# DLRM interaction tower: per-sample Gram blocks by column tiles, 16-column folds, and the placement of the later layers

A Trainium2 kernel in raw Bass, reviewed for correctness before it was run.

## The reference

~~~python
import numpy as np
import jax
import jax.numpy as jnp
def _softmax(x, axis=-1):
    return jax.nn.softmax(x, axis=axis)
def _gelu(x):
    return jax.nn.gelu(x, approximate=True)
def _silu(x):
    return jax.nn.silu(x)
def _sigmoid(x):
    return jax.nn.sigmoid(x)
def _layernorm(x, axis=-1, eps=1e-05):
    m = jnp.mean(x, axis=axis, keepdims=True)
    v = jnp.var(x, axis=axis, keepdims=True)
    return (x - m) / jnp.sqrt(v + eps)
def _scatter_add(tgt, idx, src, axis=0):
    return tgt.at[idx].add(src)
def _segment_sum(src, seg, n):
    return jax.ops.segment_sum(src, seg, n)
kernel_name = 'mk_dlrm_tower_d1_rec_r8_85b26d'
def setup_inputs(seed: int=0):
    np.random.seed(seed)
    _w = jnp.asarray
    def _rec_inputs():
        import jax
        import jax.numpy as jnp
        _tk = jax.random.key(seed)
        dense_ctx = jax.random.normal(jax.random.fold_in(_tk, 190), (2048, 16), jnp.float32)
        ids = jnp.stack([jax.random.randint(jax.random.fold_in(_tk, 200 + f), (2048,), 0, v, jnp.int32) for f, v in enumerate([1250, 1250, 12500, 12500, 1000, 1250, 12500, 1000, 1000, 12500, 1250, 1250, 1250, 1000, 1250, 1250, 1000, 1250, 1000, 1250, 1250, 12500, 1250, 12500, 1250, 12500, 1250, 12500, 1250, 1000, 1000, 1000])], axis=1)
        tbl_0 = 0.05 * jax.random.normal(jax.random.fold_in(_tk, 500 + 0), (1250, 256), jnp.float32)
        tbl_1 = 0.05 * jax.random.normal(jax.random.fold_in(_tk, 500 + 1), (1250, 256), jnp.float32)
        tbl_2 = 0.05 * jax.random.normal(jax.random.fold_in(_tk, 500 + 2), (12500, 256), jnp.float32)
        tbl_3 = 0.05 * jax.random.normal(jax.random.fold_in(_tk, 500 + 3), (12500, 256), jnp.float32)
        tbl_4 = 0.05 * jax.random.normal(jax.random.fold_in(_tk, 500 + 4), (1000, 256), jnp.float32)
        tbl_5 = 0.05 * jax.random.normal(jax.random.fold_in(_tk, 500 + 5), (1250, 256), jnp.float32)
        tbl_6 = 0.05 * jax.random.normal(jax.random.fold_in(_tk, 500 + 6), (12500, 256), jnp.float32)
        tbl_7 = 0.05 * jax.random.normal(jax.random.fold_in(_tk, 500 + 7), (1000, 256), jnp.float32)
        tbl_8 = 0.05 * jax.random.normal(jax.random.fold_in(_tk, 500 + 8), (1000, 256), jnp.float32)
        tbl_9 = 0.05 * jax.random.normal(jax.random.fold_in(_tk, 500 + 9), (12500, 256), jnp.float32)
        tbl_10 = 0.05 * jax.random.normal(jax.random.fold_in(_tk, 500 + 10), (1250, 256), jnp.float32)
        tbl_11 = 0.05 * jax.random.normal(jax.random.fold_in(_tk, 500 + 11), (1250, 256), jnp.float32)
        tbl_12 = 0.05 * jax.random.normal(jax.random.fold_in(_tk, 500 + 12), (1250, 256), jnp.float32)
        tbl_13 = 0.05 * jax.random.normal(jax.random.fold_in(_tk, 500 + 13), (1000, 256), jnp.float32)
        tbl_14 = 0.05 * jax.random.normal(jax.random.fold_in(_tk, 500 + 14), (1250, 256), jnp.float32)
        tbl_15 = 0.05 * jax.random.normal(jax.random.fold_in(_tk, 500 + 15), (1250, 256), jnp.float32)
        tbl_16 = 0.05 * jax.random.normal(jax.random.fold_in(_tk, 500 + 16), (1000, 256), jnp.float32)
        tbl_17 = 0.05 * jax.random.normal(jax.random.fold_in(_tk, 500 + 17), (1250, 256), jnp.float32)
        tbl_18 = 0.05 * jax.random.normal(jax.random.fold_in(_tk, 500 + 18), (1000, 256), jnp.float32)
        tbl_19 = 0.05 * jax.random.normal(jax.random.fold_in(_tk, 500 + 19), (1250, 256), jnp.float32)
        tbl_20 = 0.05 * jax.random.normal(jax.random.fold_in(_tk, 500 + 20), (1250, 256), jnp.float32)
        tbl_21 = 0.05 * jax.random.normal(jax.random.fold_in(_tk, 500 + 21), (12500, 256), jnp.float32)
        tbl_22 = 0.05 * jax.random.normal(jax.random.fold_in(_tk, 500 + 22), (1250, 256), jnp.float32)
        tbl_23 = 0.05 * jax.random.normal(jax.random.fold_in(_tk, 500 + 23), (12500, 256), jnp.float32)
        tbl_24 = 0.05 * jax.random.normal(jax.random.fold_in(_tk, 500 + 24), (1250, 256), jnp.float32)
        tbl_25 = 0.05 * jax.random.normal(jax.random.fold_in(_tk, 500 + 25), (12500, 256), jnp.float32)
        tbl_26 = 0.05 * jax.random.normal(jax.random.fold_in(_tk, 500 + 26), (1250, 256), jnp.float32)
        tbl_27 = 0.05 * jax.random.normal(jax.random.fold_in(_tk, 500 + 27), (12500, 256), jnp.float32)
        tbl_28 = 0.05 * jax.random.normal(jax.random.fold_in(_tk, 500 + 28), (1250, 256), jnp.float32)
        tbl_29 = 0.05 * jax.random.normal(jax.random.fold_in(_tk, 500 + 29), (1000, 256), jnp.float32)
        tbl_30 = 0.05 * jax.random.normal(jax.random.fold_in(_tk, 500 + 30), (1000, 256), jnp.float32)
        tbl_31 = 0.05 * jax.random.normal(jax.random.fold_in(_tk, 500 + 31), (1000, 256), jnp.float32)
        _rk = jax.random.fold_in(_tk, 7)
        W_top1 = 0.0441942 * jax.random.normal(jax.random.fold_in(_tk, 801), (512, 512), jnp.float32)
        W_top2 = 0.0441942 * jax.random.normal(jax.random.fold_in(_tk, 802), (512, 256), jnp.float32)
        W_top3 = 0.0625 * jax.random.normal(jax.random.fold_in(_tk, 803), (256, 1), jnp.float32)
        b_top1 = jnp.zeros((512,), jnp.float32)
        b_top2 = jnp.zeros((256,), jnp.float32)
        return (dense_ctx, ids, tbl_0, tbl_1, tbl_2, tbl_3, tbl_4, tbl_5, tbl_6, tbl_7, tbl_8, tbl_9, tbl_10, tbl_11, tbl_12, tbl_13, tbl_14, tbl_15, tbl_16, tbl_17, tbl_18, tbl_19, tbl_20, tbl_21, tbl_22, tbl_23, tbl_24, tbl_25, tbl_26, tbl_27, tbl_28, tbl_29, tbl_30, tbl_31, W_top1, b_top1, W_top2, b_top2, W_top3)
    dense_ctx, ids, tbl_0, tbl_1, tbl_2, tbl_3, tbl_4, tbl_5, tbl_6, tbl_7, tbl_8, tbl_9, tbl_10, tbl_11, tbl_12, tbl_13, tbl_14, tbl_15, tbl_16, tbl_17, tbl_18, tbl_19, tbl_20, tbl_21, tbl_22, tbl_23, tbl_24, tbl_25, tbl_26, tbl_27, tbl_28, tbl_29, tbl_30, tbl_31, W_top1, b_top1, W_top2, b_top2, W_top3 = _rec_inputs()
    def _L0_rec_setup():
        import jax, jax.numpy as jnp
        import numpy as np
        B, N, D = (1024, 32, 256)
        key = jax.random.key(seed)
        x = jax.random.normal(key, (B, N, D), dtype=jnp.float32)
        return {'x': x}
    _L0_rec_all = _L0_rec_setup()
    _L0_rec_in = {k: v for k, v in _L0_rec_all.items() if k in ()}
    del _L0_rec_all
    return {'dense_ctx': dense_ctx, 'ids': ids, 'tbl_0': tbl_0, 'tbl_1': tbl_1, 'tbl_2': tbl_2, 'tbl_3': tbl_3, 'tbl_4': tbl_4, 'tbl_5': tbl_5, 'tbl_6': tbl_6, 'tbl_7': tbl_7, 'tbl_8': tbl_8, 'tbl_9': tbl_9, 'tbl_10': tbl_10, 'tbl_11': tbl_11, 'tbl_12': tbl_12, 'tbl_13': tbl_13, 'tbl_14': tbl_14, 'tbl_15': tbl_15, 'tbl_16': tbl_16, 'tbl_17': tbl_17, 'tbl_18': tbl_18, 'tbl_19': tbl_19, 'tbl_20': tbl_20, 'tbl_21': tbl_21, 'tbl_22': tbl_22, 'tbl_23': tbl_23, 'tbl_24': tbl_24, 'tbl_25': tbl_25, 'tbl_26': tbl_26, 'tbl_27': tbl_27, 'tbl_28': tbl_28, 'tbl_29': tbl_29, 'tbl_30': tbl_30, 'tbl_31': tbl_31, 'W_top1': W_top1, 'b_top1': b_top1, 'W_top2': W_top2, 'b_top2': b_top2, 'W_top3': W_top3}
def reference(dense_ctx, ids, tbl_0, tbl_1, tbl_2, tbl_3, tbl_4, tbl_5, tbl_6, tbl_7, tbl_8, tbl_9, tbl_10, tbl_11, tbl_12, tbl_13, tbl_14, tbl_15, tbl_16, tbl_17, tbl_18, tbl_19, tbl_20, tbl_21, tbl_22, tbl_23, tbl_24, tbl_25, tbl_26, tbl_27, tbl_28, tbl_29, tbl_30, tbl_31, W_top1, b_top1, W_top2, b_top2, W_top3):
    import jax
    import jax.numpy as jnp
    def _L0_rec_ref(x):
        import jax, jax.numpy as jnp
        import numpy as np
        B, N, D = (1024, 32, 256)
        b, n, d = x.shape
        iu, ju = jnp.triu_indices(n, k=1)
        dots = jnp.einsum('bnd,bmd->bnm', x, x)
        return dots[:, iu, ju]
    e = jnp.stack([tbl_0[ids[:, 0]], tbl_1[ids[:, 1]], tbl_2[ids[:, 2]], tbl_3[ids[:, 3]], tbl_4[ids[:, 4]], tbl_5[ids[:, 5]], tbl_6[ids[:, 6]], tbl_7[ids[:, 7]], tbl_8[ids[:, 8]], tbl_9[ids[:, 9]], tbl_10[ids[:, 10]], tbl_11[ids[:, 11]], tbl_12[ids[:, 12]], tbl_13[ids[:, 13]], tbl_14[ids[:, 14]], tbl_15[ids[:, 15]], tbl_16[ids[:, 16]], tbl_17[ids[:, 17]], tbl_18[ids[:, 18]], tbl_19[ids[:, 19]], tbl_20[ids[:, 20]], tbl_21[ids[:, 21]], tbl_22[ids[:, 22]], tbl_23[ids[:, 23]], tbl_24[ids[:, 24]], tbl_25[ids[:, 25]], tbl_26[ids[:, 26]], tbl_27[ids[:, 27]], tbl_28[ids[:, 28]], tbl_29[ids[:, 29]], tbl_30[ids[:, 30]], tbl_31[ids[:, 31]]], axis=1)
    z = _L0_rec_ref(e)
    z = z.reshape(z.shape[0], -1)
    h = jnp.concatenate([z, dense_ctx], axis=1)
    h = jnp.maximum(h @ W_top1 + b_top1, 0.0)
    h = jnp.maximum(h @ W_top2 + b_top2, 0.0)
    y = h @ W_top3
    return y
_drawn_inputs = setup_inputs
def setup_inputs(seed=0):
    import zlib
    import numpy as np
    out = dict(_drawn_inputs(seed))
    spreads = {'b_top1': (0.0, 0.1), 'b_top2': (0.0, 0.1)}
    factors = {}
    for name, (base, spread) in spreads.items():
        noise = np.random.default_rng([zlib.crc32(name.encode()), seed]).standard_normal(out[name].shape)
        drawn = base * np.exp(spread * noise) if base else spread * noise
        out[name] = jnp.asarray(drawn.astype(out[name].dtype))
    for name, factor in factors.items():
        out[name] = (out[name] * factor).astype(out[name].dtype)
    return out
~~~

## The kernel before

This version passed the check below.

~~~python
from contextlib import ExitStack
import concourse.bass as bass
from concourse import mybir
F32 = mybir.dt.float32
U32 = mybir.dt.uint32
ALU = mybir.AluOpType
ACT = mybir.ActivationFunctionType
P = 128
N_FIELDS = 32
QUAD = P // N_FIELDS
def dlrm_tower(nc, index_t, base_t, dense_t, table, w1_t, b1_t, w2, b2_t, w3_t, out):
    NQ = index_t.shape[1]
    D = table.shape[1]
    ND = dense_t.shape[1]
    H1, H2 = w2.shape
    HALVES = D // P
    UQ, FQ, TQ = 2, 8, P // QUAD
    UNITS, TILES = NQ // UQ, NQ // TQ
    UPF, FPT = FQ // UQ, TQ // FQ
    UPT = UPF * FPT
    M1C, M2C = H1 // P, H2 // P
    KC = N_FIELDS // QUAD
    ROWS, COLS = 16, 6
    EARLY = 16
    assert HALVES == 2 and ND <= N_FIELDS and UNITS % ROWS == 0
    with ExitStack() as ctx:
        def sb(name, shape, dt=F32):
            return ctx.enter_context(nc.sbuf_tensor(name, shape, dt))
        def pb(name, shape):
            return ctx.enter_context(nc.psum_tensor(name, shape, F32))
        def sem(name):
            return ctx.enter_context(nc.semaphore(name))
        raw = sb("raw", [P, NQ], U32)
        base = sb("base", [P, 1], U32)
        index = sb("index", [P, NQ], U32)
        rows = [sb(f"rows{r}", [P, UQ, D]) for r in range(ROWS)]
        cols = [sb(f"cols{r}", [P, HALVES, UQ, P]) for r in range(COLS)]
        pairs = [sb(f"pairs{p}", [P, KC, P]) for p in range(2)]
        hidden1 = sb("hidden1", [P, M1C, P])
        hidden2 = sb("hidden2", [P, M2C, P])
        score = sb("score", [1, TILES, P])
        w1_sb = sb("w1_sb", [P, KC, H1])
        w2_sb = sb("w2_sb", [P, M1C, H2])
        w3_sb = sb("w3_sb", [P, M2C])
        b1_sb = sb("b1_sb", [P, M1C])
        b2_sb = sb("b2_sb", [P, M2C])
        identity = sb("identity", [P, P])
        ps_turn = [pb(f"ps_turn{k}", [P, HALVES, UQ, P]) for k in range(2)]
        ps_gram = [pb(f"ps_gram{k}", [P, FQ, P]) for k in range(2)]
        ps_l1 = pb("ps_l1", [P, M1C, P])
        ps_l23 = pb("ps_l23", [P, 512])
        index_loaded = [sem(f"index_loaded{i}") for i in range(2)]
        index_ready = sem("index_ready")
        gathered = [sem(f"gathered{r}") for r in range(ROWS)]
        transposed, cols_ready = sem("transposed"), sem("cols_ready")
        gram_done, pairs_ready = sem("gram_done"), sem("pairs_ready")
        pairs_zeroed = sem("pairs_zeroed")
        dense_loaded = [sem(f"dense_loaded{p}") for p in range(2)]
        identity_zeroed, identity_ready = sem("identity_zeroed"), sem("identity_ready")
        w1_loaded, w_loaded = sem("w1_loaded"), sem("w_loaded")
        l1_done, hidden1_ready = sem("l1_done"), sem("hidden1_ready")
        l2_done, hidden2_ready = sem("l2_done"), sem("hidden2_ready")
        l3_done, score_ready = sem("l3_done"), sem("score_ready")
        stored = sem("stored")
        block = ctx.enter_context(nc.Block())
        @block.sync
        def _(sp):
            sp.dma_start(base[:, :], base_t).then_inc(index_loaded[0], 16)
            sp.dma_start(raw[:, 0:EARLY], index_t[:, 0:EARLY]).then_inc(index_loaded[0], 16)
            sp.dma_start(raw[:, EARLY:NQ], index_t[:, EARLY:NQ]).then_inc(index_loaded[1], 16)
            def load_dense(n):
                sp.dma_start(pairs[n % 2][0:ND, 0, :], dense_t[n]).then_inc(dense_loaded[n % 2], 16)
            sp.wait_ge(pairs_zeroed, 2)
            load_dense(0)
            load_dense(1)
            sp.dma_start(b1_sb[:, :], b1_t).then_inc(w_loaded, 16)
            sp.dma_start(b2_sb[:, :], b2_t).then_inc(w_loaded, 16)
            sp.dma_start(w3_sb[:, :], w3_t).then_inc(w_loaded, 16)
            sp.dma_start(w1_sb[:, :, :], w1_t).then_inc(w1_loaded, 16)
            sp.dma_start(w2_sb[:, :, :], w2.rearrange("(m p) n -> p m n", p=P)).then_inc(w_loaded, 16)
            for n in range(TILES):
                if n + 2 < TILES:
                    sp.wait_ge(l1_done, n + 1)
                    load_dense(n + 2)
                sp.wait_ge(score_ready, n + 1)
                sp.dma_start(out[n:n + 1, :], score[:, n, :]).then_inc(stored, 16)
            sp.wait_ge(stored, 16 * TILES)
        @block.gpsimd
        def _(pool):
            pool.memset(identity[:, :], 0.0).then_inc(identity_zeroed, 1)
            pool.wait_ge(identity_zeroed, 1)
            pool.affine_select(out=identity[:, :], in_=identity[:, :], compare_op=ALU.not_equal, fill=1.0,
                               base=0, pattern=[[-1, P]], channel_multiplier=1).then_inc(identity_ready, 1)
            pool.wait_ge(index_ready, 1)
            for u in range(UNITS):
                if UQ * u == EARLY:
                    pool.wait_ge(index_ready, 2)
                if u >= ROWS:
                    pool.wait_ge(transposed, u - ROWS + 1)
                for k in range(UQ):
                    q = UQ * u + k
                    pool.indirect_dma_start(
                        out=rows[u % ROWS][:, k, :], out_offset=None, in_=table,
                        in_offset=bass.IndirectOffsetOnAxis(ap=index[:, q:q + 1], axis=0),
                    ).then_inc(gathered[u % ROWS], 16)
        @block.tensor
        def _(pe):
            def transposes(u):
                pe.wait_ge(gathered[u % ROWS], 16 * UQ * (u // ROWS + 1))
                if u >= 2:
                    pe.wait_ge(cols_ready, u - 1)
                for h in range(HALVES):
                    for k in range(UQ):
                        last = pe.transpose(ps_turn[u % 2][:, h, k, :],
                                            rows[u % ROWS][:, k, h * P:(h + 1) * P], identity[:, :])
                last.then_inc(transposed, 1)
            def gram(u):
                f = u // UPF
                pe.wait_ge(cols_ready, u + 1)
                if u % UPF == 0 and f >= 2:
                    pe.wait_ge(pairs_ready, f - 1)
                for k in range(UQ):
                    for h in range(HALVES):
                        x = cols[u % COLS][:, h, k, :]
                        last = pe.matmul(ps_gram[f % 2][:, UQ * (u % UPF) + k, :], x, x,
                                         start=(h == 0), stop=(h == HALVES - 1))
                last.then_inc(gram_done, 1)
            def layer1(n):
                pe.wait_ge(pairs_ready, FPT * (n + 1))
                pe.wait_ge(dense_loaded[n % 2], 16 * (n // 2 + 1))
                if n == 0:
                    pe.wait_ge(w1_loaded, 16)
                else:
                    pe.wait_ge(hidden1_ready, n)
                for m in range(M1C):
                    for c in range(KC):
                        last = pe.matmul(ps_l1[:, m, :], w1_sb[:, c, m * P:(m + 1) * P], pairs[n % 2][:, c, :],
                                         start=(c == 0), stop=(c == KC - 1))
                last.then_inc(l1_done, 1)
            def layer2(n):
                pe.wait_ge(hidden1_ready, n + 1)
                if n == 0:
                    pe.wait_ge(w_loaded, 64)
                else:
                    pe.wait_ge(score_ready, n)
                for m in range(M2C):
                    for c in range(M1C):
                        last = pe.matmul(ps_l23[:, m * P:(m + 1) * P], w2_sb[:, c, m * P:(m + 1) * P],
                                         hidden1[:, c, :], start=(c == 0), stop=(c == M1C - 1))
                last.then_inc(l2_done, 1)
            def layer3(n):
                pe.wait_ge(hidden2_ready, n + 1)
                for m in range(M2C):
                    last = pe.matmul(ps_l23[0:1, H2:H2 + P], w3_sb[:, m:m + 1], hidden2[:, m, :],
                                     start=(m == 0), stop=(m == M2C - 1))
                last.then_inc(l3_done, 1)
            pe.wait_ge(identity_ready, 1)
            for u in range(UNITS):
                transposes(u)
                if u >= 1:
                    gram(u - 1)
                n, at = u // UPT - 1, u % UPT
                if n >= 0:
                    if at == 2:
                        layer1(n)
                    if at == 4:
                        layer2(n)
                    if at == 6:
                        layer3(n)
            gram(UNITS - 1)
            layer1(TILES - 1)
            layer2(TILES - 1)
            layer3(TILES - 1)
        @block.scalar
        def _(act):
            def evacuate(u):
                act.wait_ge(transposed, u + 1)
                if u >= COLS:
                    act.wait_ge(gram_done, u - COLS + 1)
                act.copy(cols[u % COLS][:, :, :, :], ps_turn[u % 2][:, :, :, :]).then_inc(cols_ready, 1)
            def relu1(n):
                act.wait_ge(l1_done, n + 1)
                if n == 0:
                    act.wait_ge(w_loaded, 64)
                else:
                    act.wait_ge(l2_done, n)
                for m in range(M1C):
                    last = act.activation(hidden1[:, m, :], ps_l1[:, m, :], ACT.Relu, bias=b1_sb[:, m:m + 1])
                last.then_inc(hidden1_ready, 1)
            for u in range(UNITS):
                evacuate(u)
                n, at = u // UPT - 1, u % UPT
                if n >= 0 and at == 3:
                    relu1(n)
            relu1(TILES - 1)
        @block.vector
        def _(dve):
            def make_index(i, q0, q1):
                dve.tensor_tensor(index[:, q0:q1], raw[:, q0:q1], base[:, 0:1].broadcast_to([P, q1 - q0]), ALU.add
                                  ).then_inc(index_ready, 1)
            def regroup(f):
                n, u = f // FPT, f % FPT
                dve.wait_ge(gram_done, UPF * (f + 1))
                if n >= 2 and u == 0:
                    dve.wait_ge(l1_done, n - 1)
                for q in range(QUAD):
                    c0 = 1 if q == 0 else 0
                    for j in range(QUAD):
                        last = dve.tensor_copy(
                            pairs[n % 2][N_FIELDS * q:N_FIELDS * (q + 1), c0:KC, TQ * j + FQ * u:TQ * j + FQ * (u + 1)]
                            .rearrange("p c g -> p g c"),
                            ps_gram[f % 2][N_FIELDS * j:N_FIELDS * (j + 1), :,
                                           N_FIELDS * j + KC * q + c0:N_FIELDS * j + KC * (q + 1)])
                last.then_inc(pairs_ready, 1)
            def relu2(n):
                dve.wait_ge(l2_done, n + 1)
                if n == 0:
                    dve.wait_ge(w_loaded, 64)
                for m in range(M2C):
                    last = dve.tensor_scalar(hidden2[:, m, :], ps_l23[:, m * P:(m + 1) * P], b2_sb[:, m:m + 1],
                                             0.0, ALU.add, ALU.max)
                last.then_inc(hidden2_ready, 1)
            def take_score(n):
                dve.wait_ge(l3_done, n + 1)
                dve.tensor_copy(score[:, n, :], ps_l23[0:1, H2:H2 + P]).then_inc(score_ready, 1)
            for p in range(2):
                dve.memset(pairs[p][0:N_FIELDS, 0, :], 0.0).then_inc(pairs_zeroed, 1)
            dve.wait_ge(index_loaded[0], 32)
            make_index(0, 0, EARLY)
            dve.wait_ge(index_loaded[1], 16)
            make_index(1, EARLY, NQ)
            for f in range(UNITS // UPF):
                regroup(f)
                n, at = f // FPT - 1, f % FPT
                if n >= 0 and at == 0:
                    relu2(n)
                    take_score(n)
            relu2(TILES - 1)
            take_score(TILES - 1)
def kernel(**inputs):
    import numpy as np
    import concourse.bacc as bacc
    from concourse.bass_utils import run_bass_kernel_spmd
    nc = bacc.Bacc("TRN2", target_bir_lowering=False, num_devices=1)
    arrays = {}
    def dram(name, a):
        a = np.ascontiguousarray(a)
        arrays[f"in_{name}"] = a
        return nc.dram_tensor(f"in_{name}", a.shape, mybir.dt.from_np(a.dtype), kind="ExternalInput").ap()
    ids = np.asarray(inputs["ids"])
    n_samples = ids.shape[0]
    tiles = n_samples // P
    rows = [inputs[f"tbl_{f}"].shape[0] for f in range(N_FIELDS)]
    starts = np.array([sum(rows[:f]) for f in range(N_FIELDS)], np.uint32)
    index_t = dram("index_t", ids.reshape(-1, P).T.astype(np.uint32))
    base_t = dram("base_t", np.tile(starts, QUAD).reshape(P, 1))
    table = dram("table", np.concatenate([np.asarray(inputs[f"tbl_{f}"]) for f in range(N_FIELDS)]))
    dense = np.asarray(inputs["dense_ctx"])
    nd = dense.shape[1]
    dense_t = dram("dense_t", dense.reshape(tiles, P // QUAD, QUAD, nd).transpose(0, 3, 2, 1).reshape(tiles, nd, P))
    w1 = np.asarray(inputs["W_top1"])
    kc = N_FIELDS // QUAD
    w1_t = np.zeros((QUAD, N_FIELDS, kc, w1.shape[1]), w1.dtype)
    for i in range(N_FIELDS):
        for k in range(i + 1, N_FIELDS):
            w1_t[k // kc, i, k % kc] = w1[i * (2 * N_FIELDS - 1 - i) // 2 + k - i - 1]
    w1_t[0, 0:nd, 0] = w1[N_FIELDS * (N_FIELDS - 1) // 2:]
    w1_t = dram("w1_t", w1_t.reshape(P, kc, -1))
    w2 = dram("W_top2", inputs["W_top2"])
    b1_t, b2_t, w3_t = (dram(n, np.asarray(inputs[n]).reshape(-1, P).T) for n in ("b_top1", "b_top2", "W_top3"))
    out = nc.dram_tensor("scores", (tiles, P), F32, kind="ExternalOutput").ap()
    dlrm_tower(nc, index_t, base_t, dense_t, table, w1_t, b1_t, w2, b2_t, w3_t, out)
    result = run_bass_kernel_spmd(nc, [arrays], core_ids=[0])
    scores = np.asarray(result.results[0]["scores"])
    return scores.reshape(tiles, QUAD, P // QUAD).transpose(0, 2, 1).reshape(n_samples, 1)
~~~

## The change

Each gathered column holds four samples of 32 fields, and only the four 32×32 diagonal blocks of its Gram matrix are used. The change computes just those blocks, each as a 128×32 by 128×32 product written to its own 32-partition band of PSUM. A fold of sixteen columns then fits one 2 KiB bank, so FQ rises from 8 to 16 and the Vector engine issues half as many regroup copies, each twice as long. Layers 2 and 3 move later in the unit loop to match the longer fold.

~~~diff
--- before.py
+++ after.py
@@ -13,9 +13,9 @@
     D = table.shape[1]
     ND = dense_t.shape[1]
     H1, H2 = w2.shape
     HALVES = D // P
-    UQ, FQ, TQ = 2, 8, P // QUAD
+    UQ, FQ, TQ = 2, 16, P // QUAD
     UNITS, TILES = NQ // UQ, NQ // TQ
     UPF, FPT = FQ // UQ, TQ // FQ
     UPT = UPF * FPT
     M1C, M2C = H1 // P, H2 // P
@@ -45,9 +45,9 @@
         b1_sb = sb("b1_sb", [P, M1C])
         b2_sb = sb("b2_sb", [P, M2C])
         identity = sb("identity", [P, P])
         ps_turn = [pb(f"ps_turn{k}", [P, HALVES, UQ, P]) for k in range(2)]
-        ps_gram = [pb(f"ps_gram{k}", [P, FQ, P]) for k in range(2)]
+        ps_gram = [pb(f"ps_gram{k}", [P, FQ, N_FIELDS]) for k in range(2)]
         ps_l1 = pb("ps_l1", [P, M1C, P])
         ps_l23 = pb("ps_l23", [P, 512])
         index_loaded = [sem(f"index_loaded{i}") for i in range(2)]
         index_ready = sem("index_ready")
@@ -120,11 +120,12 @@
                 if u % UPF == 0 and f >= 2:
                     pe.wait_ge(pairs_ready, f - 1)
                 for k in range(UQ):
                     for h in range(HALVES):
-                        x = cols[u % COLS][:, h, k, :]
-                        last = pe.matmul(ps_gram[f % 2][:, UQ * (u % UPF) + k, :], x, x,
-                                         start=(h == 0), stop=(h == HALVES - 1))
+                        for j in range(QUAD):
+                            x = cols[u % COLS][:, h, k, N_FIELDS * j:N_FIELDS * (j + 1)]
+                            last = pe.matmul(ps_gram[f % 2][N_FIELDS * j:N_FIELDS * (j + 1), UQ * (u % UPF) + k, :],
+                                             x, x, start=(h == 0), stop=(h == HALVES - 1))
                 last.then_inc(gram_done, 1)
             def layer1(n):
                 pe.wait_ge(pairs_ready, FPT * (n + 1))
                 pe.wait_ge(dense_loaded[n % 2], 16 * (n // 2 + 1))
@@ -162,11 +163,11 @@
                 n, at = u // UPT - 1, u % UPT
                 if n >= 0:
                     if at == 2:
                         layer1(n)
-                    if at == 4:
+                    if at == UPF + 1:
                         layer2(n)
-                    if at == 6:
+                    if at == UPF + 4:
                         layer3(n)
             gram(UNITS - 1)
             layer1(TILES - 1)
             layer2(TILES - 1)
@@ -208,10 +209,9 @@
                     for j in range(QUAD):
                         last = dve.tensor_copy(
                             pairs[n % 2][N_FIELDS * q:N_FIELDS * (q + 1), c0:KC, TQ * j + FQ * u:TQ * j + FQ * (u + 1)]
                             .rearrange("p c g -> p g c"),
-                            ps_gram[f % 2][N_FIELDS * j:N_FIELDS * (j + 1), :,
-                                           N_FIELDS * j + KC * q + c0:N_FIELDS * j + KC * (q + 1)])
+                            ps_gram[f % 2][N_FIELDS * j:N_FIELDS * (j + 1), :, KC * q + c0:KC * (q + 1)])
                 last.then_inc(pairs_ready, 1)
             def relu2(n):
                 dve.wait_ge(l2_done, n + 1)
                 if n == 0:
~~~

## The check

The check is the build for the chip, then a run in the instruction-level simulator with its race detector on. The run must end, and the outputs must be finite and agree with the reference within bounds. The ways it can end:

A. it passes
B. a data race: two accesses to the same memory (SBUF, PSUM or DRAM) that nothing orders, a PSUM bank conflict among them
C. a semaphore race: a wait that different increments can meet, or an increment or clear that is not ordered with a wait and can change what the wait sees
D. deadlock or hang: instructions wait on each other for ever, whether the build finds the cycle, the simulator stops, or the run times out
E. NaN or inf turns up in an output or on the way
F. wrong values: finite, but they differ from the reference by more than the check allows
G. a read of memory that was never written or still holds another tile's data, or an access out of bounds
H. the build refuses the kernel: no space, an operand or instruction that the hardware rules do not allow, or a check of the builder such as low-precision accumulation
I. the chip stops the program with an error

## The review, before the run

**Numbers.** NQ = 512, UNITS = 256 and TILES = 16. UPF goes from 4 to 8 and FPT from 4 to 2, while UPT stays 16. There are 32 folds.

**PSUM space.** Each `ps_gram` is 16×32 fp32, exactly 2 KiB. With two `ps_turn`, two `ps_gram`, `ps_l1` and `ps_l23`, six banks of eight are used, and every tensor fills a whole bank. No matmul output crosses a bank.

**Accumulation bits.** The loop order is k, h, j, so four groups are open in one bank at once. Each starts in a different quadrant, `N_FIELDS * j`. The Trainium skill (PSUM page) says a first matmul clears bits over the bank times the quadrants it writes, and that groups in different quadrants are independent. Within quadrant j the order is h=0 start, h=1 add, then the next k. No second start falls inside an open group. Clearing for the next slot leaves finished data in place. A simulator that cleared bits over all 128 partitions would lose the h=0 half for j=0..2.

**Column tiles.** Outputs start at partitions 0, 32, 64 and 96 with M = 32, while both operands start at partition 0 with K = 128. No tile position is passed, so the builder must take it from the output's start. The skill's TensorE page lists 0/32/64/96 as legal column positions. Every PE output in the previous version started at partition 0, so nothing there proves that 96 is accepted. This is the least trusted place.

**`gram_done`.** There is one increment per unit, on the j=3, h=1, k=1 matmul. The skill's TensorE page says matmuls in different tiles complete in program order, so the last increment covers all sixteen.

**Gram bank reuse.** `regroup(f)` waits for 8(f+1), which is all of fold f. The first matmul of fold f waits `pairs_ready >= f - 1`, so `regroup(f-2)` has finished with that bank. PE writes and DVE reads therefore never meet in one bank.

**`cols` reuse.** `evacuate(u)` waits `gram_done >= u - 5`, so the unit that last used the slot has been read. This is unchanged.

**`pairs`.** `layer1(n)` waits 2(n+1), which is both folds of its tile. The overwrite two tiles later waits `l1_done >= n - 1` at `u == 0`, and DVE order covers `u == 1`. Row block 0 of chunk 0 stays reserved for the dense features through `c0`.

**Deadlock.**
- DVE runs `regroup(2n+2)`, `relu2(n)`, `take_score(n)`, `regroup(2n+3)`.
- `regroup(2n+2)` needs `gram_done` 16(n+1)+8, issued by PE at local trip `at == 8`.
- `layer2` is at 9 and `layer3` at 12. `layer3` waits on `relu2(n)`, whose two inputs were issued earlier.
- Leaving `layer3` at 6 would have stopped PE before the gram that `regroup(2n+2)` needs.
- The gram at `at == 9` opens fold 2n+3 and needs only `regroup(2n+1)`, which precedes `relu2(n)`.
- ACT's `relu1(n)` at 3 follows `layer1(n)` at 2 and `layer2(n-1)` from the previous tile.
- The store queue's `score_ready` waits come well before the dense load each later tile needs.
- The tail supplies `gram_done` 256, `pairs_ready` 32 and `score_ready` 15 before `layer2(15)`.

**Layout.** Block entry [32j+i, slot, m] is the dot of fields i and m of sample j. The read `KC*q + c0 : KC*(q+1)` equals the old read without its 32j offset. The destination `TQ*j + FQ*u` covers 0..15 and 16..31 for each j. Copy shapes match at [32, 16, 8] or [32, 16, 7]. The host weight, dense and output layouts do not depend on FQ.

**Uninitialised reads.** All 16 slots × 4 bands × 32 columns are written before `regroup` reads them.

**Numerics.** The operands are the same fp32 values and each dot keeps the same two-half accumulation.

**Other PSUM and hidden buffers.** `ps_l23`, `ps_l1`, `hidden1` and `hidden2` keep their waits, and only the issue points moved.

Chances: A 0.71, B 0.04, C 0.01, D 0.03, E 0.01, F 0.05, G 0.02, H 0.12, I 0.01.

Forecast: A

## The result

The version passed the check. It also gave the right result on a Trainium2 chip.

## An earlier try

An earlier version of this change deadlocked:

~~~text
DeadlockException: Deadlock detected!
simulate(): machine quiescent with 25 timeline(s) still parked — deadlock:
  core 0 I-2469: parked on DeviceAcquire { device: Engine { engine: PE, component: WAIT_STAGE }, role: OTHER, parts: DeviceParts { mask: 65535, mode: 0 } }
  core 0 I-2469: parked on SemWait { wait: SyncWait { sync_type: semaphore, id: 133, ant_name: Some("hidden2_ready"), wait_mode: sem_ge_imm, wait_value: Some(1), wait_reg: None }, receive_overhead_ns: 29 }
  core 0 I-2470: parked on DeviceAcquire { device: Engine { engine: PE, component: WAIT_STAGE }, role: OTHER, parts: DeviceParts { mask: 65535, mode: 0 } }
  core 0 I-2472: parked on DeviceAcquire { device: Engine { engine: PE, component: WAIT_STAGE }, role: OTHER, parts: DeviceParts { mask: 65535, mode: 0 } }
  core 0 I-392: parked on SemWait { wait: SyncWait { sync_type: semaphore, id: 119, ant_name: Some("transposed"), wait_mode: sem_ge_imm, wait_value: Some(24), wait_reg: None }, receive_overhead_ns: 8 }
  core 0 I-66: parked on SemWait { wait: SyncWait { sync_type: semaphore, id: 135, ant_name: Some("score_ready"), wait_mode: sem_ge_imm, wait_value: Some(1), wait_reg: None }, receive_overhead_ns: 0 }
[cut]
~~~

From that version to this one:

~~~diff
--- before.py
+++ after.py
@@ -164,9 +164,9 @@
                 if n >= 0:
                     if at == 2:
                         layer1(n)
-                    if at == 4:
+                    if at == UPF + 1:
                         layer2(n)
-                    if at == 6:
+                    if at == UPF + 4:
                         layer3(n)
             gram(UNITS - 1)
             layer1(TILES - 1)
~~~

## Which parts matter

Each of these was run through the same check:

- the change without its part at lines 17 to 17 (from `UQ, FQ, TQ = 2, 8, P // QUAD`) of the kernel before: passed the check
- the change without its part at lines 49 to 49 (from `ps_gram = [pb(f"ps_gram{k}", [P, FQ, P]) for k in range(2)]`) of the kernel before: was refused by the build ("AssertionError: ran out of PSUM while allocating tensor ps_gram1 (dt.float32[128, 16, 128]) /   line 272, in kernel: dlrm_tower(nc, index_t, base_t, dense_t, table, w1_t, b1_t, w2, b2_t, w3_t, out) /   line 49, in dlrm_tower: ps_gram = [pb(f"ps_gram{k}", [P, FQ, P]) for k in range(2)]")
- the change without its part at lines 124 to 126 (from `x = cols[u % COLS][:, h, k, :]`) of the kernel before: was refused by the build ("AssertionError: matmul output free dimension mismatch: expected 128 (rhs free dimension), but got 32 /   line 271, in kernel: dlrm_tower(nc, index_t, base_t, dense_t, table, w1_t, b1_t, w2, b2_t, w3_t, out) /   line 106, in dlrm_tower: @block.tensor")

## Why

**Placing layer 3.** This is the only place where a try is known to have failed, and only two placements changed afterwards.
- On PE, `gram(u - 1)` comes before the layer calls of the same trip. Layer 3 of tile n therefore sits at trip 16n+16+`at`.
- On DVE, `relu2(n)` comes after `regroup(2n+2)`, because it runs only where `f % FPT` is 0 and FPT is now 2.
- `regroup(2n+2)` waits `gram_done >= 16n+24`. The last of those increments comes from `gram(16n+23)`, which PE issues in trip 16n+24, where `at` is 8.

**The earlier try.** It issued layer 3 where `at == 6`, which for n = 0 is trip 22. PE then had `gram(21)` behind it and `gram(22)` and `gram(23)` still ahead. In code order, `layer3(0)` comes before `gram(23)` on PE, and `regroup(2)` comes before `relu2(0)` on DVE. PE waited for `hidden2_ready` to reach 1, which takes `relu2(0)`, and by the code DVE waited for `gram_done` 24, which only PE could raise.

The log agrees. It shows `hidden2_ready` with `wait_value: Some(1)`. It also shows `transposed` waiting for 24, which matches the 23 units (0 to 22) transposed by the time PE stopped in trip 22. The waits on `transposed` and `score_ready` are consequences. The log is cut and shows no DVE line, so DVE's position comes from the code.

**What the new placement does.** `UPF + 4` is 12, four trips past the last gram needed. `UPF + 1` keeps layer 2 ahead of layer 3. By count, layer 3 at 8 would suffice with layer 2 left at 4; this is not run, and layer 3 at 8 behind a layer 2 at 9 would not do, since `relu2(n)` needs layer 2. There is room on the other side too. The first PE instructions that need `regroup(2n+3)`, which follows `relu2(n)` and `take_score(n)` on DVE, are those of `layer1(n + 1)` in trip 16n+34, after layer 2 in trip 16n+25 and layer 3 in trip 16n+28; the first gram that needs it is in trip 16n+41.

With FQ left at 8 the version passed. There `regroup(4n+4)` needs a gram at `at == 4`, and layer 3 falls at 8.

**Four groups open in one bank.** The loops run k, h, j, so four starts are followed by four adds. Each start is in another 32-partition band, through `N_FIELDS * j:N_FIELDS * (j + 1)`. The Trainium skill's PSUM page says a start clears bits only in the quadrants it writes.

Had clearing covered all partitions, bands 0 to 2 would have lost their first half. The pass and the right result on the chip speak against that. Moving h outside k would put a second start into a band with an open group, which on the chip would drop the first half of slot k = 0 there (not run).

**Space and shapes.** `[P, FQ, N_FIELDS]` is 16 × 32 × 4 bytes, one 2 KiB bank. Kept at `[P, FQ, P]`, each buffer would be 8 KiB. Two of them beside two 2 KiB `ps_turn` buffers exceed 16 KiB, and the build refused that at `ps_gram1`. The old full-width product into the narrow buffer was refused as well: "expected 128 (rhs free dimension), but got 32". These parts have to go together.

**Reuse of the gram banks.** The first gram of fold f waits `pe.wait_ge(pairs_ready, f - 1)`, so `regroup(f-2)` has finished. `regroup(f)` waits `UPF * (f + 1)`, the whole fold. One increment per unit covers sixteen matmuls, since PE matmuls complete in issue order by the skill's TensorE page.

**Not settled.** No timing is shown, so whether the narrower products and fewer copies make the kernel faster is open. No run isolates the loop order or the changed `regroup` slice.

## On a chip

A simulator pass alone leaves open whether the chip clears accumulation bits per 32-partition band as this loop order needs; the skill's PSUM page says the chip raises no error when a start clears another group's bits. Here a run on a Trainium2 chip is reported with the right result, which covers that point and the column positions 32, 64 and 96 for these inputs.

## The review in hindsight

The forecast was right. The deciding step was the deadlock count: it found that `regroup(2n+2)` needs a gram issued at `at == 8`, that layer 3 is now at 12, and that "Leaving `layer3` at 6 would have stopped PE before the gram that `regroup(2n+2)` needs." That last sentence describes exactly the earlier try that deadlocked.

The accumulation argument also held. It compared the loop order with the quadrant rule and worked out what clearing over all partitions would have lost.

The place it trusted least, column tiles beginning at partitions 32 to 96 with no position passed, was accepted by the build. It was fair to single out, since every PE output in the version before started at partition 0.

One line was asserted and not counted: the store queue's `score_ready` waits come "well before the dense load". Counting bears it out. `load_dense(n + 3)` follows the wait for tile n's score, layer 3 of tile n is issued in trip 16n+28, and `layer1(n + 3)` is in trip 16n+66.

## What to carry to other kernels

When a fold or batch size changes, recount every hard-coded trip at which one engine waits for another. Write down which later instruction of the waiting engine the other engine still needs. Here a doubled fold moved a required gram from local trip 4 to local trip 8, and a layer left at trip 6 deadlocked. When several accumulation groups share a PSUM bank, check that no second start falls in a 32-partition quadrant whose group is still open.
